# A change to a kernel

A Trainium2 kernel in raw Bass. Each change is traced through the code before it is run; then its result is given, and at the end why.

## The inputs

From the reference program:

~~~python
kernel_name = 'mk_xattn_seq_d1_seqx_r4_4a12cb'
~~~

The reference program's inputs, by name, type and shape:

~~~text
x: float32 [4, 512, 320]
ctx_2048: float32 [4, 512, 512]
fside_Bx4x4_0: float32 [4, 4, 4]
L0_xattn_w_q: float32 [320, 320]
L0_xattn_w_k: float32 [512, 320]
L0_xattn_w_v: float32 [512, 320]
L0_xattn_w_k_ip: float32 [512, 320]
L0_xattn_w_v_ip: float32 [512, 320]
L0_xattn_w_out: float32 [320, 320]
L0_xattn_b_out: float32 [320]
~~~

## The kernel

This version passes the check below. Parts that the changes do not touch are left out, as marked.

~~~python
import concourse.bass as bass
from concourse import mybir
from contextlib import ExitStack
def cross_attention_kernel(
    nc: bass.Bass,
    x: bass.AP,
    x_t: bass.AP,
    ctx_t: bass.AP,
    ctx_ip_t: bass.AP,
    bbox: bass.AP,
    w_q: bass.AP,
    w_k: bass.AP,
    w_v: bass.AP,
    w_k_ip: bass.AP,
    w_v_ip: bass.AP,
    w_out: bass.AP,
    b_out: bass.AP,
    grid: bass.AP,
    eye: bass.AP,
    out: bass.AP,
):
    fp32 = mybir.dt.float32
    f32r = mybir.dt.float32r
    ALU = mybir.AluOpType
    ACT = mybir.ActivationFunctionType
    AX = mybir.AxisListType
    B, S, D = x.shape
    C = ctx_t.shape[1]
    H, DH, NIP = 20, D // 20, 8
    T = ctx_t.shape[2] - NIP
    NEG = -10000.0
    GH = 4
    NG = H // GH
    NT = 4
    QT, KT = S // NT, T // NT
    HT = 128 // DH
    NC = C // 128
    TILES = [(t, min(128, D - 128 * t)) for t in range((D + 127) // 128)]
    ND = len(TILES)
    PARTS = 2
    PAIRS = [(0, 0), (0, 1), (1, 0)]
    SR = DH * len(PAIRS)
    HALF = 64
    RUN, AGAIN = (1, 0), (0, 2)
    FILLS = 2 * 2 * 2
    STEPS, SLOTS = NG * NT, GH
    UNITS = STEPS * SLOTS
    LEAD = 6
    WIDE = STEPS - LEAD + 1
    SCALE = float(DH) ** -0.5
    MIDDLE = [
        [("q", 0, 2)],
        [("q", 0, 1), ("k", 0, 1)],
        [("mt", 1, 1), ("k", 0, 2)],
        [("k", 0, 1), ("q", 1, 1)],
        [("q", 1, 2)],
        [("k", 1, 2)],
        [("mt", 2, 1), ("k", 1, 2)],
        [("pt", 0, 1), ("qk", 2, 2)],
        [("pt", 1, 1), ("qk", 2, 2)],
        [("oip", 0, 1), ("oip", 1, 1)],
        [("mt", 3, 1), ("oip", 2, 1), ("v", 0, 1)],
        [("v", 0, 3)],
        [("f", 0, 3), ("f", 1, 1)],
        [("f", 1, 2), ("v", 1, 2)],
        [("mt", 4, 1), ("v", 1, 2), ("v", 2, 1)],
        [("v", 2, 3), ("v", 3, 1)],
        [("v", 3, 3)],
        [("f", 2, 3), ("ipk", 0, 1)],
        [("mt", 0, 1), ("ipk", 1, 1)],
        [("f", 3, 3), ("ipt", 0, 1), ("ipt", 1, 1)],
    ]
    FIRST = [
        [("kip", 0, 1)],
        [("vip", 0, 4)],
        [("mt", 1, 1), ("ipk_first", 0, 1)],
        [("ipk_first", 1, 1), ("q", 0, 1)],
        [("q", 0, 2)],
        [("k", 0, 2)],
        [("mt", 2, 1), ("k", 0, 2)],
        [("ipt_first", 0, 1), ("ipt_first", 1, 1)],
        [("q", 1, 2)],
        [("q", 1, 1), ("k", 1, 1)],
        [("mt", 3, 1), ("k", 1, 2)],
        [("k", 1, 1), ("qk", 2, 1)],
        [("qk", 2, 2)],
        [("qk", 2, 1), ("v", 0, 2)],
        [("mt", 4, 1), ("v", 0, 2), ("v", 1, 1)],
        [("v", 1, 3)],
        [("v", 2, 3)],
        [("v", 2, 1), ("v", 3, 3)],
        [("mt", 0, 1), ("v", 3, 1), ("ipk", 0, 1), ("ipk", 1, 1)],
        [("ipt", 0, 1), ("ipt", 1, 1)],
    ]
    FINAL = [
        [], [], [("mt", 1, 1)], [],
        [("pt", 0, 1)],
        [("pt", 1, 1)],
        [("mt", 2, 1), ("oip", 0, 1)],
        [("oip", 1, 1)],
        [("oip", 2, 1)],
        [("f", 0, 3)],
        [("mt", 3, 1)],
        [("f", 1, 3)],
        [],
        [("f", 2, 3)],
        [("mt", 4, 1)],
        [("f", 3, 3)],
        [("pt_last", 0, 1)],
        [("den", NG - 2, 1), ("num", NG - 2, 1)],
        [("pt_last", 1, 1)],
        [],
    ]
    PIECES = {"q": ND, "k": NC, "qk": NC, "v": NC, "f": ND, "vip": NC}
    BEFORE_MX = [("q", 0), ("k", 0), ("q", 1), ("k", 1), ("qk", 2)]
    AHEAD = [[("v", 0, 4), ("v", 1, 4), ("v", 2, 2)]]
    WITH_MX = [[("v", 2, 1)], [("v", 2, 1)], [("v", 3, 1)], [("v", 3, 1)], [("v", 3, 1)], [("v", 3, 1)],
               [], [], [("mt", 0, 1)], [], [], []]
    WARM_UP = 6
    PROJ = [("q", 0), ("k", 0), ("q", 1), ("k", 1), ("qk", 2)]
    NP = len(PROJ)
    STORES = [1] * (NP - 1) + [2]
    def steps_of(b):
        return FIRST if b == 0 else FINAL if b == B - 1 else MIDDLE
    def pieces_of(steps):
        begun, found = {}, []
        for step in steps:
            found.append([])
            for kind, i, n in step:
                for _ in range(n):
                    c = begun.get((kind, i), 0)
                    begun[kind, i] = c + 1
                    found[-1].append(((kind, i), c))
        return found
    def is_end(task, c):
        return c == PIECES.get(task[0], 1) - 1
    def ends_of(b):
        found = {}
        for s, step in enumerate(pieces_of(steps_of(b))):
            for n, (task, c) in enumerate(step):
                if is_end(task, c):
                    late = n == len(step) - 1 and s < STEPS - 1
                    found.setdefault((s + 1, 1) if late else (s, SLOTS - 1), []).append(task)
        return found
    def batch_of(task, b):
        if task[0] == "kip":
            return 0
        if task[0] in ("q", "k", "qk", "v", "ipk", "ipt") or task == ("mt", 0):
            return b + 1
        return b - 1 if task[0] in ("pt", "oip", "f") else b
    PRO, EPI = "prologue", "epilogue"
    TURN = {}
    def take_turns():
        order = [(PRO, (task, c)) for task in BEFORE_MX for c in range(PIECES.get(task[0], 1))]
        order += [(PRO, piece) for step in pieces_of(AHEAD + WITH_MX) for piece in step]
        for b in range(B):
            order += [(b, piece) for step in pieces_of(steps_of(b)) for piece in step]
        order += [(EPI, (("oip", t), 0)) for t in range(ND)]
        held, used, since, ended = [None] * NW, [0] * NW, [-3, -2, -1], 0
        for n, (phase, (task, c)) in enumerate(order):
            if c == 0:
                bank = min((k for k in range(NW) if held[k] is None), key=lambda k: since[k])
                held[bank] = task
                TURN[phase, task] = [bank, used[bank], None]
                used[bank] += 1
            bank = TURN[phase, task][0]
            if is_end(task, c):
                ended += 1
                held[bank], since[bank] = None, n
                TURN[phase, task][2] = ended
    NW = 3
    take_turns()
    def done(phase, task):
        return TURN[phase, task][2]
    def made_in(b):
        return PRO if b == 0 else b - 1
    def phase_of_mt(n):
        b, g = n // NG, n % NG
        return (made_in(b), ("mt", 0)) if g == 0 else (b, ("mt", g))
    ctx = ExitStack()
    with ctx:
        def sb(name, shape, dt=fp32):
            return ctx.enter_context(nc.sbuf_tensor(name, shape, dt))
        def pb(name):
            return ctx.enter_context(nc.psum_tensor(name, [128, 512], fp32))
        def sem(name):
            return ctx.enter_context(nc.semaphore(name))
        wqd = sb("wqd", [128, ND, D])
        wkd = sb("wkd", [128, NC, D])
        wv = sb("wv", [128, NC, D])
        wo = sb("wo", [128, ND, D])
        wip = sb("wip", [128, NC, D])
        bias = sb("bias", [128, D])
        idf = sb("idf", [128, 128])
        pick = sb("pick", [128, 2, GH * DH])
# ... lines 196 to 204 left out
        P = sb("P", [KT, 2, GH, S])
# ... lines 206 to 217 left out
        kipp = sb("kipp", [128, PARTS, ND, B * NIP])
        kipb = sb("kipb", [128, ND, PARTS, B, 2 * HT * NIP])
        own = sb("own", [128, 2, HT])
        ipk = sb("ipk", [128, 2, S])
        vips = sb("vips", [B * NIP, D])
        vblocks = sb("vblocks", [128, B, ND, 128])
        vb = sb("vb", [128, ND, 128])
        ips = sb("ips", [128, NT, H * NIP])
        ipp = sb("ipp", [128, NT, H * NIP])
        ipmax = sb("ipmax", [128, NT * H])
        ipden = sb("ipden", [128, NT * H])
        pT = sb("pT", [128, 2, S])
        boxes = sb("boxes", [128, B, 4, 4])
        gxy = sb("gxy", [128, NT, 2])
        compared = sb("compared", [128, 4, B * NT * 4])
        anyin = sb("anyin", [128, B * NT])
        mask = sb("mask", [128, B, NT, NIP])
        parts_d = nc.dram_tensor("parts_scratch", [NP, PARTS * 128, S], fp32, kind="Internal").ap()
        vip_d = nc.dram_tensor("vip_scratch", [B * NIP, D], fp32, kind="Internal").ap()
        den_d = nc.dram_tensor("den_scratch", [NG, GH, S], fp32, kind="Internal").ap()
        st_bank = [pb(f"st_bank{i}") for i in range(2)]
        mx_bank = [pb(f"mx_bank{i}") for i in range(2)]
        pv_bank = pb("pv_bank")
        work = [pb(f"work{i}") for i in range(NW)]
        wide_bank = st_bank + mx_bank
        tail_bank = mx_bank + st_bank
        x_in, c_in, xres_in = sem("x_in"), sem("c_in"), sem("xres_in")
        wq_in, wk_in, wv_in, wo_in = sem("wq_in"), sem("wk_in"), sem("wv_in"), sem("wo_in")
        wip_in, eye_in, box_in, cip_in, bias_in = (sem("wip_in"), sem("eye_in"), sem("box_in"),
                                                   sem("cip_in"), sem("bias_in"))
        wq_dims, wk_dims, wip_dims = sem("wq_dims"), sem("wk_dims"), sem("wip_dims")
        zeroed_v, zeroed_p = sem("zeroed_v"), sem("zeroed_p")
        work_done = sem("work_done")
        work_free = [sem(f"work_free{i}") for i in range(NW)]
        first_part = [sem(f"first_part{i}") for i in range(NP)]
        parts_out = [sem(f"parts_out{i}") for i in range(NP)]
        stacked = [sem(f"stacked{t}") for t in range(ND)]
        values_made = sem("values_made")
        mx_done, mx_read = sem("mx_done"), sem("mx_read")
        m_rows = sem("m_rows")
        st_done, exp_done, pv_done = sem("st_done"), sem("exp_done"), sem("pv_done")
        og_made = sem("og_made")
        placed = [sem(f"placed{g}") for g in range(NG)]
        den_placed = [sem(f"den_placed{t}") for t in range(ND)]
        den_in = [sem("den_in_even"), sem("den_in_odd")]
        den_inv, den_out, normed = sem("den_inv"), sem("den_out"), sem("normed")
        own_made, kip_first, kip_parts, kip_made = sem("own_made"), sem("kip_first"), sem("kip_parts"), sem("kip_made")
        vip_out, vblocks_in, vb_made = sem("vip_out"), sem("vblocks_in"), sem("vb_made")
        box_step, mask_made = sem("box_step"), sem("mask_made")
# ... lines 267 to 275 left out
        def drained(phase, task):
            bank, uses, _ = TURN[phase, task]
            return work_free[bank], uses + 1
        def bank_of(phase, task):
            return work[TURN[phase, task][0]]
        def columns_by_dim(weights, ordered, t, odd):
            rows = TILES[t][1]
            n = rows // DH // 2
            at = slice(128 * t, 128 * t + rows)
            nch = ordered.shape[1]
            return (ordered[:, :, at].rearrange("p c (d two h) -> p two c d h", d=DH, h=n)[:, odd],
                    weights[:, 0:nch, at].rearrange("p c (h two d) -> p two c d h", two=2, d=DH)[:, odd])
        def scratch_of(kind, t):
            rows = TILES[t][1]
            if rows == 128:
                return parts_d[2 * t + kind], rows
            return parts_d[NP - 1, kind * PARTS * rows:(kind + 1) * PARTS * rows], rows
        def stores_of(i):
            for kind, t in ([(i % 2, i // 2)] if i < NP - 1 else [(0, ND - 1), (1, ND - 1)]):
                scratch, rows = scratch_of(kind, t)
                r = 0 if rows == 128 else kind * rows
                yield scratch[0:PARTS * rows].rearrange("(i r) s -> r i s", i=PARTS), parts[r:r + rows, i]
        def halves_of(kind, t):
            scratch, rows = scratch_of(kind, t)
            stack, width = (qst, S) if kind == 0 else (kst, T)
            pairs_of_heads = slice(t * HT // 2, (t * HT + rows // DH) // 2)
            for odd in range(2):
                source = scratch[0:PARTS * rows].rearrange("(r two h) s -> two r h s", two=2, h=rows // DH // 2)[odd]
                for slot, n in ((RUN[kind], PARTS), (AGAIN[kind], 1)):
                    at = odd * HALF + slot * DH
                    yield stack[at:at + n * DH, pairs_of_heads, :], source[0:n * DH, :, 0:width]
        @block.sync
        def _(sp):
            def load_x(b):
                for t, rows in TILES:
                    sp.dma_start(xT[0:rows, t, :], x_t[b, 128 * t:128 * t + rows]).then_inc(x_in, 16)
            def load_ctx(b):
                sp.dma_start(cT[:, :, :], ctx_t[b].rearrange("(c p) n -> p c n", p=128)).then_inc(c_in, 16)
            def store_parts(i, b):
                sp.wait_ge(*drained(made_in(b), PROJ[i]))
                if b > 0:
                    sp.wait_ge(stacked[i // 2], 16 * FILLS * b)
                for scratch, source in stores_of(i):
                    sp.dma_start(scratch, source).then_inc(parts_out[i], 16)
            def fill_stack(kind, t, b, units_done):
                tile = 2 * t + kind if t < ND - 1 else NP - 1
                sp.wait_ge(parts_out[tile], 16 * STORES[tile] * (b + 1))
                if units_done is None:
                    sp.wait_ge(zeroed_p, 2)
                else:
                    sp.wait_ge(st_done, units_done)
                for stack, source in halves_of(kind, t):
                    sp.dma_start(stack, source).then_inc(stacked[t], 16)
            def fill_stacks(t, b, units_done):
                fill_stack(0, t, b, units_done)
                fill_stack(1, t, b, units_done)
            def place_den(b, g):
                n = NG * b + g
                sp.wait_ge(og_made, n + 1)
                if n >= 2:
                    sp.wait_ge(den_out, 16 * (n - 1))
                sp.dma_start(denc[:, n % 2, :], og[DH:128:2 * DH, n % 2, :].rearrange("j (r w) -> j r w", r=128 // GH)).then_inc(den_in[n % 2], 16)
            def place_num(b, g):
                n = NG * b + g
                t, r = g // 2, (g % 2) * GH * DH
                if b > 0 and (b, ("oip", t)) in TURN:
                    sp.wait_ge(*drained(b, ("oip", t)))
                for j in range(GH):
                    sp.dma_start(num[r + j * DH:r + (j + 1) * DH, t, :], og[2 * DH * j:2 * DH * j + DH, n % 2, :]).then_inc(placed[g], 16)
            def load_residual(b):
                if b > 0:
                    sp.wait_ge(stored, 16 * NT * b)
                sp.dma_start(xres[:, :, :], x[b].rearrange("(n p) d -> p n d", p=QT)).then_inc(xres_in, 16)
            def store_output(b, i):
                sp.wait_ge(*drained(b + 1, ("f", i)))
                sp.dma_start(out[b, i * QT:(i + 1) * QT], ob[:, i]).then_inc(stored, 16)
            def store_ip_values():
                sp.wait_ge(*drained(0, ("vip", 0)))
                sp.dma_start(vip_d, vips[:, :]).then_inc(vip_out, 16)
            def lay_blocks(heads):
                sp.wait_ge(vip_out, 16)
                sp.wait_ge(zeroed_p, 3)
                for h in heads:
                    t, r = h // HT, h % (2 * HT) * NIP
                    sp.dma_start(vblocks[r:r + NIP, :, t, h % HT * DH:(h % HT + 1) * DH],
                                 vip_d.rearrange("(b k) c -> k b c", k=NIP)[:, :, h * DH:(h + 1) * DH]).then_inc(vblocks_in, 16)
            def place_last_group(b):
                n = NG * b + NG - 1
                place_den(b, NG - 1)
                for j in range(GH):
                    sp.dma_start(num[j * DH:(j + 1) * DH, ND - 1, :], og[2 * DH * j:2 * DH * j + DH, n % 2, :]).then_inc(placed[NG - 1], 16)
# ... lines 367 to 372 left out
            store_parts(0, 0)
            fill_stack(0, 0, 0, None)
            sp.wait_ge(stacked[0], 16 * FILLS)
            store_parts(2, 0)
# ... lines 377 to 413 left out
            for b in range(1, B - 1):
# ... lines 415 to 431 left out
                store_output(b - 1, 1)
                fill_stacks(1, b + 1, UNITS * b + 16 * SLOTS)
                place_den(b, 3)
                place_num(b, 3)
# ... lines 436 to 441 left out
            b = B - 1
            fill_stacks(2, b, UNITS * b)
            place_last_group(b - 1)
            place_den(b, 0)
# ... lines 446 to 462 left out
        def _(pe):
            def wait_drained(phase, tasks):
                for bank in range(NW):
                    counts = [drained(phase, task)[1] for task in tasks if TURN[phase, task][0] == bank]
                    if counts:
                        pe.wait_ge(work_free[bank], max(counts))
            def piece(which, c, b, phase):
                kind, i = which
                at, uses, _ = TURN[phase, which]
                bank = work[at]
                ends = is_end(which, c)
                if c == 0 and uses > 0:
                    pe.wait_ge(work_free[at], uses)
                if kind == "q":
                    if i == 0 and c == 0:
                        pe.wait_ge(x_in, 16 * ND * (b + 1))
                    last = nc.tensor.matmul(bank[:, :], wqd[:, c, 128 * i:128 * (i + 1)],
                                            xT[:, c, :], start=(c == 0), stop=ends)
                elif kind == "k":
                    if i == 0 and c == 0:
                        pe.wait_ge(c_in, 16 * (b + 1))
                    last = nc.tensor.matmul(bank[:, :], wkd[:, c, 128 * i:128 * (i + 1)],
                                            cT[:, c, :], start=(c == 0), stop=ends)
                elif kind == "qk":
                    if c < ND:
                        nc.tensor.matmul(bank[0:64, :], wqd[:, c, 128 * i:D], xT[:, c, :],
                                         start=(c == 0), stop=(c == ND - 1))
                    last = nc.tensor.matmul(bank[64:128, :], wkd[:, c, 128 * i:D], cT[:, c, :],
                                            start=(c == 0), stop=ends)
                elif kind == "v":
                    last = nc.tensor.matmul(bank[0:KT, 0:D], cT[:, c, i * KT:(i + 1) * KT], wv[:, c, :],
                                            start=(c == 0), stop=ends)
                elif kind == "mt":
                    n = NG * b + i
                    pe.wait_ge(mx_read, SLOTS * NT * (n + 1))
                    last = nc.tensor.transpose(bank[0:GH * NT, 0:128], mrow[:, n % 2, :], idf[:, :])
                elif kind in ("ipk", "ipk_first"):
                    if kind == "ipk_first" and i == 0:
                        pe.wait_ge(kip_made, PARTS * ND)
                    wait_drained(made_in(b), [("q", 0), ("q", 1)] if i == 0 else [("qk", 2)])
                    tiles = (0, 1) if i == 0 else (2,)
                    for m, (pq, pk) in enumerate(PAIRS):
                        for t in tiles:
                            rows = TILES[t][1]
                            cols = 128 if rows == 128 else rows // DH * NIP
                            last = nc.tensor.matmul(bank[0:cols, :], kipb[0:rows, t, pk, b, 0:cols].bitcast(f32r),
                                                    parts[0:rows, 2 * t, pq, :].bitcast(f32r),
                                                    start=(m == 0 and t == tiles[0]),
                                                    stop=(m == len(PAIRS) - 1 and t == tiles[-1]))
                elif kind in ("ipt", "ipt_first"):
                    wait_drained(phase, [(kind.replace("ipt", "ipk"), j) for j in range(2)])
                    for n in (2 * i, 2 * i + 1):
                        at = n % 2 * H * NIP
                        nc.tensor.transpose(bank[:, at:at + 128], ipk[:, 0, n * QT:(n + 1) * QT], idf[:, :])
                        last = nc.tensor.transpose(bank[:, at + 128:at + H * NIP], ipk[0:H * NIP - 128, 1, n * QT:(n + 1) * QT],
                                                   idf[0:H * NIP - 128, 0:H * NIP - 128])
                elif kind in ("pt", "pt_last"):
                    pe.wait_ge(ip_probs, b + 1)
                    cols = min(128, H * NIP - 128 * i)
                    for n in range(NT):
                        last = nc.tensor.transpose(bank[0:cols, n * QT:(n + 1) * QT],
                                                   ipp[:, n, 128 * i:128 * i + cols], idf[:, :])
                elif kind == "oip":
                    if i == 0:
                        if phase == EPI:
                            wait_drained(B - 1, [("pt_last", 0), ("pt_last", 1)])
                        else:
                            wait_drained(phase, [("pt", 0), ("pt", 1)])
                        pe.wait_ge(vb_made, b + 1)
                    last = nc.tensor.matmul(bank[0:TILES[i][1], :], vb[:, i, 0:TILES[i][1]], pT[:, i // 2, :],
                                            start=True, stop=True)
                elif kind == "f":
                    if i == 0 and c == 0:
                        pe.wait_ge(wo_in, 16 * ND)
                        wait_drained(phase, [("oip", t) for t in range(ND)])
                    last = nc.tensor.matmul(bank[:, 0:D], oT[:, c, i * QT:(i + 1) * QT], wo[:, c, :],
                                            start=(c == 0), stop=ends)
                elif kind in ("den", "num"):
                    n = NG * b + i
                    pe.wait_ge(og_made, n + 1)
                    pe.wait_ge(pick_made, 1)
                    last = nc.tensor.matmul(bank[64:64 + GH * DH, :], pick[:, 1 if kind == "den" else 0, :],
                                            og[:, n % 2, :], start=True, stop=True)
                elif kind == "kip":
                    pe.wait_ge(cip_in, 16)
                    pe.wait_ge(wip_dims, 2 * ND)
                    for t, rows in TILES:
                        for cc in range(NC):
                            last = nc.tensor.matmul(bank[0:rows, t * B * NIP:(t + 1) * B * NIP],
                                                    wipd[:, cc, 128 * t:128 * t + rows], cipT[:, cc, :],
                                                    start=(cc == 0), stop=(cc == NC - 1))
                elif kind == "vip":
                    if c == 0:
                        pe.wait_ge(wip_in, 32)
                    last = nc.tensor.matmul(bank[0:B * NIP, 0:D], cipT[:, c, :], wip[:, c, :],
                                            start=(c == 0), stop=ends)
                if ends:
                    last.then_inc(work_done, 1)
            def st(b, s, j, wide, first_wide):
                g, kt = s // NT, s % NT
                h = g * GH + j
                i = UNITS * b + s * SLOTS + j
                if kt == 0 and j == 0:
                    pe.wait_ge(m_rows, 16 * (NG * b + g + 1))
                if first_wide and j >= 2:
                    pe.wait_ge(mx_read, UNITS * (b + 1))
                elif wide and not first_wide:
                    pe.wait_ge(exp_done, i - 3)
                elif i >= 2:
                    pe.wait_ge(exp_done, i - 1)
                bank = wide_bank[j] if wide else st_bank[j % 2]
                at = j % 2 * HALF
                nc.tensor.matmul(bank[0:KT, :], kst[at:at + SR + 1, h // 2, kt * KT:(kt + 1) * KT].bitcast(f32r),
                                 qst[at:at + SR + 1, h // 2, :].bitcast(f32r),
                                 start=True, stop=True).then_inc(st_done, 1)
            def mx(b, u, j):
                g, n = u // NT, u % NT
                h = g * GH + (j ^ 1)
                i = UNITS * b + u * SLOTS + j
                if n == 0 and j == 0 and g % 2 == 0:
                    pe.wait_ge(stacked[g // 2], 16 * FILLS * (b + 1))
                if i >= 2:
                    pe.wait_ge(mx_read, i - 1)
                at = h % 2 * HALF
                nc.tensor.matmul(mx_bank[j % 2][:, 0:T], qst[at:at + SR, h // 2, n * QT:(n + 1) * QT].bitcast(f32r),
                                 kst[at:at + SR, h // 2, :].bitcast(f32r),
                                 start=True, stop=True).then_inc(mx_done, 1)
            def pv(b, s):
                g, kt = s // NT, s % NT
                if kt == 0:
                    pe.wait_ge(values_made, NG * b + g + 1)
                    if NG * b + g > 0:
                        pe.wait_ge(og_made, NG * b + g)
                pe.wait_ge(exp_done, UNITS * b + (s + 1) * SLOTS)
                for j in range(GH):
                    last = nc.tensor.matmul(pv_bank[32 * j:32 * (j + 1), :], vaug[:, kt, g * GH + j, :],
                                            P[:, s % 2, j, :], start=(kt == 0), stop=(kt == NT - 1))
                last.then_inc(pv_done, 1)
            def before(b, s):
                if s > 0:
                    pv(b, s - 1)
                elif b > 0:
                    pv(b - 1, STEPS - 1)
            def iteration(b):
                has_next = b < B - 1
                pieces = pieces_of(steps_of(b))
                for s in range(STEPS):
                    wide = not has_next and s >= WIDE
                    u = s + LEAD
                    for first in range(0, SLOTS, 2):
                        for j in (first, first + 1):
                            st(b, s, j, wide, wide and s == WIDE)
                            if u < STEPS:
                                mx(b, u, j)
                            elif has_next:
                                mx(b + 1, u - STEPS, j)
                        if first == (2 if wide else 0):
                            before(b, s)
                            early = 2 if pieces[s] and pieces[s][0][0][0] == "mt" else 1
                            for which, c in pieces[s][:early]:
                                piece(which, c, batch_of(which, b), b)
                    for which, c in pieces[s][early:]:
                        piece(which, c, batch_of(which, b), b)
            pe.wait_ge(zeroed_v, 1)
            for _ in range(WARM_UP):
                nc.tensor.matmul(work[2][:, :], pT[:, 1, 0:128], pT[:, 1, :], start=True, stop=True)
            pe.wait_ge(zeroed_v, 5)
            for which in BEFORE_MX:
                if which[0] in ("q", "qk"):
                    pe.wait_ge(wq_dims, 2 * (which[1] + 1))
                if which[0] in ("k", "qk"):
                    pe.wait_ge(wk_dims, 2 * (which[1] + 1))
                for c in range(PIECES[which[0]]):
                    piece(which, c, 0, PRO)
            pe.wait_ge(wv_in, 16)
            for which, c in pieces_of(AHEAD)[0]:
                piece(which, c, 0, PRO)
            for p, pieces in enumerate(pieces_of(AHEAD + WITH_MX)[1:]):
                for j in (p % 2 * 2, p % 2 * 2 + 1):
                    mx(0, p // 2, j)
                for which, c in pieces:
                    piece(which, c, 0, PRO)
            for b in range(B):
                iteration(b)
            piece(("oip", 0), 0, B - 1, EPI)
            pv(B - 1, STEPS - 1)
            piece(("oip", 1), 0, B - 1, EPI)
            pe.wait_ge(og_made, NG * B)
            pe.wait_ge(pick_made, 1)
            nc.tensor.matmul(pv_bank[0:GH * DH, :], pick[:, 1, :], og[:, (NG * B - 1) % 2, :],
                             start=True, stop=True).then_inc(picked, 1)
            piece(("oip", 2), 0, B - 1, EPI)
            wait_drained(EPI, [("oip", 0)])
            nc.tensor.matmul(bank_of(EPI, ("oip", 0))[0:GH * DH, :], pick[:, 0, :], og[:, (NG * B - 1) % 2, :],
                             start=True, stop=True).then_inc(picked, 1)
            pe.wait_ge(mx_read, UNITS * B)
            pe.wait_ge(exp_done, UNITS * B)
            def tail_project(i, t):
                return nc.tensor.matmul(tail_bank[i][:, 0:D], oT[:, t, i * QT:(i + 1) * QT], wo[:, t, :],
                                        start=(t == 0), stop=(t == ND - 1))
            for i in range(NT):
                tail_project(i, 0)
            wait_drained(EPI, [("oip", 1)])
            for i in range(NT):
                tail_project(i, 1)
# ... lines 668 to 670 left out
        def _(act):
            def copy_out(dst, src, phase, which):
                nc.scalar.activation(dst, src, ACT.Copy).then_inc(drained(phase, which)[0], 1)
            def task(which, b, phase):
                kind, i = which
                if kind in ("oip", "f", "den", "num", "pt_last"):
                    return
                bank = bank_of(phase, which)
                act.wait_ge(work_done, done(phase, which))
                if which in PROJ:
# ... lines 681 to 683 left out
                    nc.scalar.activation(parts[:, n, 0, :].bitcast(f32r), bank[:, :], ACT.Copy).then_inc(first_part[n], 1)
                elif kind == "v":
                    if i == 0 and b > 0:
                        act.wait_ge(values_made, NG * b)
                    copy_out(vst[:, i, :], bank[0:KT, 0:D], phase, which)
                elif kind == "mt":
                    n = NG * b + i
                    if n > 0:
                        act.wait_ge(m_rows, 16 * n)
                    copy_out(mT[:, :].bitcast(f32r), bank[0:GH * NT, 0:128], phase, which)
                    put_maxima(i, phase, which)
                elif kind in ("ipk", "ipk_first"):
                    if b > 0:
                        earlier = (0, ("ipt_first", 1)) if b == 1 else (b - 2, ("ipt", 1))
                        act.wait_ge(work_done, done(*earlier))
                    rows = 128 if i == 0 else H * NIP - 128
                    nc.scalar.activation(ipk[0:rows, i, :], bank[0:rows, :], ACT.Copy,
                                         scale=SCALE).then_inc(drained(phase, which)[0], 1)
                elif kind in ("ipt", "ipt_first"):
                    if b > 0:
                        act.wait_ge(ip_masked, b)
                    copy_out(ips[:, 2 * i:2 * i + 2, :], bank[:, 0:2 * H * NIP].rearrange("p (n c) -> p n c", n=2), phase, which)
                elif kind == "pt":
                    cols = min(128, H * NIP - 128 * i)
                    copy_out(pT[0:cols, i, :], bank[0:cols, :], phase, which)
                elif kind == "kip":
                    w = B * NIP
                    nc.scalar.activation(kipf[:, 0:2, :], bank[:, 0:2 * w].rearrange("p (t m) -> p t m", t=2),
# ... lines 712 to 716 left out
                    nc.scalar.activation(kipp[0:64, 0, 2, :].bitcast(f32r), kipf[0:64, 2, :], ACT.Copy).then_inc(kip_first, 1)
                elif kind == "vip":
                    copy_out(vips[:, :], bank[0:B * NIP, 0:D], phase, which)
            def put_maxima(g, phase, which):
                act.wait_ge(*drained(phase, which))
                act.dma_start(qst[SR:128:HALF, g * GH // 2:(g + 1) * GH // 2, :].rearrange("o h s -> o (h s)"),
                              mT[:, :]).then_inc(m_rows, 16)
            def exp(b, s, j, wide):
                i = UNITS * b + s * SLOTS + j
                act.wait_ge(st_done, i + 1)
                step = STEPS * b + s
                if j == 0 and step >= 2:
                    act.wait_ge(pv_done, step - 1)
                bank = wide_bank[j] if wide else st_bank[j % 2]
                nc.scalar.activation(P[:, s % 2, j, :], bank[0:KT, :], ACT.Exp,
                                     scale=SCALE).then_inc(exp_done, 1)
            def take_output(b, g):
                n = NG * b + g
                act.wait_ge(pv_done, NT * (n + 1))
                if n >= 2:
                    earlier = n - 2
                    act.wait_ge(den_in[earlier % 2], 16 * (earlier // 2 + 1))
                    act.wait_ge(placed[earlier % NG], 16 * GH * (earlier // NG + 1))
                nc.scalar.activation(og[:, n % 2, :], pv_bank[:, :], ACT.Copy).then_inc(og_made, 1)
            def iteration(b):
                has_next = b < B - 1
                tasks = ends_of(b)
                for s in range(STEPS):
                    wide = not has_next and s >= WIDE
                    for j in range(SLOTS):
                        exp(b, s, j, wide)
                        if j == (3 if wide else 1) and s % NT == 0:
                            if s > 0:
                                take_output(b, s // NT - 1)
                            elif b > 0:
                                take_output(b - 1, NG - 1)
                        for which in tasks.get((s, j), []):
                            task(which, batch_of(which, b), b)
                        if (s, j) == (12, 0):
                            act.wait_ge(ip_shifted, b + 1)
                            nc.scalar.activation(ipp[:, :, :], ipp[:, :, :], ACT.Exp).then_inc(ip_exp, 1)
                if not has_next:
                    take_output(b, NG - 1)
            act.dma_start(wk[:, :, :], w_k.rearrange("(c p) d -> p c d", p=128)).then_inc(wk_in, 16)
            act.dma_start(boxes[:, :, :, :].rearrange("p b m c -> p (b m c)"),
                          bbox.rearrange("b m c -> (b m c)").unsqueeze(0).broadcast_to([128, B * 16])).then_inc(box_in, 16)
            act.dma_start(gxy[:, :, :], grid.rearrange("(n p) c -> p n c", p=QT)).then_inc(box_in, 16)
            act.wait_ge(wq_in, 32)
            act.wait_ge(zeroed_v, 5)
            for t in range(ND):
                for odd in range(2):
                    ordered, natural = columns_by_dim(wq, wqd, t, odd)
                    nc.scalar.activation(ordered, natural, ACT.Copy).then_inc(wq_dims, 1)
            tasks = BEFORE_MX + [which for step in pieces_of(AHEAD + WITH_MX) for which, c in step if is_end(which, c)]
            for which in tasks:
                task(which, 0, PRO)
# ... lines 773 to 784 left out
        def _(dve):
            def task(which, b, phase):
                kind, i = which
                if kind not in ("q", "k", "qk", "oip", "f", "den", "num", "pt_last"):
                    return
                bank = bank_of(phase, which)
                free = drained(phase, which)[0]
                if which in PROJ:
                    p = PROJ.index(which)
                    dve.wait_ge(first_part[p], b + 1)
                    nc.vector.tensor_tensor(parts[:, p, 1, :].bitcast(f32r), bank[:, :], parts[:, p, 0, :],
                                            ALU.subtract).then_inc(free, 1)
                    return
                dve.wait_ge(work_done, done(phase, which))
                if kind == "oip":
                    rows = TILES[i][1]
                    dve.wait_ge(normed, ND * b + i + 1)
                    nc.vector.tensor_tensor(oT[0:rows, i, :], bank[0:rows, :], num[0:rows, i, :],
                                            ALU.add).then_inc(free, 1)
                elif kind == "f":
                    if i == 0:
                        dve.wait_ge(res_made, b + 1)
                    nc.vector.tensor_tensor(ob[:, i, :], bank[:, 0:D], xres[:, i, :], ALU.add).then_inc(free, 1)
                elif kind == "pt_last":
                    cols = min(128, H * NIP - 128 * i)
                    nc.vector.tensor_copy(pT[0:cols, i, :], bank[0:cols, :]).then_inc(free, 1)
                elif kind == "den":
                    nc.vector.reciprocal(tail_inv[64:128, :], bank[64:128, :]).then_inc(free, 1)
                elif kind == "num":
                    dve.wait_ge(*drained(phase, ("den", i)))
                    nc.vector.tensor_tensor(num[64:128, i // 2, :], bank[64:128, :], tail_inv[64:128, :],
                                            ALU.mult).then_inc(free, 1)
            def row_max(b, u, j):
                n = u % NT
                group = NG * b + u // NT
                i = UNITS * b + u * SLOTS + j
                if n == 0 and j == 0 and group >= 2:
                    dve.wait_ge(work_done, done(*phase_of_mt(group - 2)))
                dve.wait_ge(mx_done, i + 1)
                head = j ^ 1
                at = (head % 2 * 2 + head // 2) * NT + n
                nc.vector.tensor_reduce(mrow[:, group % 2, at:at + 1].bitcast(f32r), mx_bank[j % 2][:, 0:T],
                                        axis=AX.X, op=ALU.max).then_inc(mx_read, 1)
            def lay_values(b, g):
                if g == 0:
                    for i in range(NT):
                        dve.wait_ge(*drained(made_in(b), ("v", i)))
                if b == 0:
                    dve.wait_ge(zeroed_p, 4)
                else:
                    dve.wait_ge(pv_done, STEPS * (b - 1) + NT * (g + 1))
                nc.vector.tensor_copy(
                    vaug[:, :, g * GH:(g + 1) * GH, 0:DH],
                    vst[:, :, g * GH * DH:(g + 1) * GH * DH].rearrange("p n (h d) -> p n h d", d=DH)).then_inc(values_made, 1)
            def invert_den(b, g):
                n = NG * b + g
                dve.wait_ge(den_in[n % 2], 16 * (n // 2 + 1))
                nc.vector.reciprocal(denc[:, n % 2, :], denc[:, n % 2, :]).then_inc(den_inv, 1)
            def finish_image_keys():
                dve.wait_ge(kip_first, 3)
                nc.vector.tensor_tensor(kipp[:, 1, 0:2, :].bitcast(f32r), kipf[:, 0:2, :], kipp[:, 0, 0:2, :],
                                        ALU.subtract).then_inc(kip_parts, 1)
                nc.vector.tensor_tensor(kipp[0:64, 1, 2, :].bitcast(f32r), kipf[0:64, 2, :], kipp[0:64, 0, 2, :],
                                        ALU.subtract).then_inc(kip_parts, 1)
            def spread_image_keys():
                dve.wait_ge(kip_parts, 2)
                dve.wait_ge(own_made, 2)
                dve.wait_ge(zeroed_p, 6)
                for t, rows in TILES:
                    n, at = rows // DH, 64 * (t % 2)
                    whose = own[0:rows, 0 if rows == 128 else 1, 0:n].unsqueeze(1).unsqueeze(3).broadcast_to([rows, B, n, NIP])
                    for i in range(PARTS):
                        nc.vector.tensor_tensor(
                            kipb[0:rows, t, i, :, at:at + n * NIP].rearrange("p b (h k) -> p b h k", k=NIP).bitcast(f32r),
                            kipp[0:rows, i, t, :].rearrange("p (b k) -> p b k", k=NIP).unsqueeze(2).broadcast_to([rows, B, n, NIP]),
                            whose, ALU.mult).then_inc(kip_made, 1)
            LAY = [{(19, j): j for j in range(NG - 1)}, {(17, 0): 0, (17, 2): 1, (18, 2): 2, (19, 0): 3}]
            def iteration(b):
                has_last, has_next = b > 0, b < B - 1
                tasks = ends_of(b)
                for s in range(STEPS):
                    for j in range(SLOTS):
                        u = s + LEAD
                        if u < STEPS:
                            row_max(b, u, j)
                        elif has_next:
                            row_max(b + 1, u - STEPS, j)
                        for which in tasks.get((s, j), []):
                            task(which, batch_of(which, b), b)
                        if (s, j) == (1, 2) and not has_last:
                            finish_image_keys()
                        if (s, j) == (1, 3) and not has_last:
                            spread_image_keys()
                        if (s, j) == (1, 0) and has_last:
                            lay_values(b, NG - 1)
                        if has_next and (s, j) in LAY[has_last]:
                            lay_values(b + 1, LAY[has_last][s, j])
                        if (s, j) == (2, 0) and has_last:
                            invert_den(b - 1, NG - 1)
                        if (s % NT, j) == (2, 0) and s > 2 and (has_next or s < 18):
# ... lines 885 to 924 left out
            nc.vector.tensor_scalar(mask_rows[:, :, 0:4], anyin[:, :].unsqueeze(2).broadcast_to([128, B * NT, 4]),
                                    NEG, None, ALU.mult).then_inc(mask_made, 1)
            dve.wait_ge(eye_in, 16)
            nc.vector.tensor_copy(pick[:, :, :].rearrange("p c (j d) -> p c j d", j=GH),
# ... lines 929 to 945 left out
            def tail_invert(i):
                q = slice(i * QT, (i + 1) * QT)
                nc.vector.reciprocal(tail_inv[0:rows, q], den_bank[0:rows, q]).then_inc(tail_inverted, 1)
            def tail_heads(i):
                q = slice(i * QT, (i + 1) * QT)
                dve.wait_ge(tail_inverted, i + 1)
                nc.vector.tensor_tensor(tail_num[0:rows, q], num_bank[0:rows, q], tail_inv[0:rows, q],
                                        ALU.mult).then_inc(tail_normed, 1)
                dve.wait_ge(tail_normed, i + 1)
                nc.vector.tensor_tensor(oT[0:rows, ND - 1, q], bank_of(EPI, ("oip", ND - 1))[0:rows, q],
                                        tail_num[0:rows, q], ALU.add).then_inc(tail_made, 1)
            def tail_output(i):
                dve.wait_ge(tail_f, i + 1)
                nc.vector.tensor_tensor(ob[:, i, :], tail_bank[i][:, 0:D], xres[:, i, :], ALU.add).then_inc(tail_ob, 1)
# ... lines 960 to 964 left out
            dve.wait_ge(picked, 2)
            dve.wait_ge(work_done, done(EPI, ("oip", ND - 1)))
            tail_heads(0)
            tail_invert(1)
# ... lines 969 to 979 left out
        def _(pool):
            def spread_den(b, g):
                n = NG * b + g
                t, r = g // 2, (g % 2) * GH * DH
                pool.wait_ge(den_inv, n + 1)
                pool.dma_start(den_d[g].rearrange("j (r w) -> j r w", r=128 // GH), denc[:, n % 2, :]).then_inc(den_out, 16)
                pool.wait_ge(den_out, 16 * (n + 1))
                if b > 0:
                    pool.wait_ge(normed, ND * (b - 1) + t + 1)
                pool.dma_start(den[r:r + GH * DH, t, :],
                               den_d[g].unsqueeze(1).broadcast_to([GH, DH, S])).then_inc(den_placed[t], 16)
            def normalise(b, t):
                rows = TILES[t][1]
                groups = range(2 * t, min(2 * t + 2, NG))
                for g in groups:
                    pool.wait_ge(placed[g], 16 * GH * (b + 1))
                pool.wait_ge(den_placed[t], 16 * len(groups) * (b + 1))
                nc.gpsimd.tensor_tensor(out=num[0:rows, t], in0=num[0:rows, t], in1=den[0:rows, t],
                                        op=ALU.mult).then_inc(normed, 1)
            def add_bias(b):
                pool.wait_ge(xres_in, 16 * (b + 1))
                nc.gpsimd.tensor_tensor(out=xres[:, :, :], in0=xres[:, :, :],
                                        in1=bias[:, :].unsqueeze(1).broadcast_to([128, NT, D]),
                                        op=ALU.add).then_inc(res_made, 1)
            heads = ipp[:, :, :].rearrange("p n (h k) -> p (n h) k", k=NIP)
            def mask_scores(b):
                for i in range(2):
                    pool.wait_ge(*(drained(0, ("ipt_first", i)) if b == 0 else drained(b - 1, ("ipt", i))))
                if b > 0:
                    pool.wait_ge(work_done, done(b, ("pt", 1)))
                for n in range(NT):
                    last = nc.gpsimd.tensor_tensor(
                        out=ipp[:, n].rearrange("p (h k) -> p h k", k=NIP),
                        in0=ips[:, n].rearrange("p (h k) -> p h k", k=NIP),
                        in1=mask[:, b, n, :].unsqueeze(1).broadcast_to([128, H, NIP]), op=ALU.add)
                last.then_inc(ip_masked, 1)
            def shift(b):
                pool.wait_ge(ip_max, b + 1)
                nc.gpsimd.tensor_tensor(out=heads, in0=heads, in1=ipmax[:, :].unsqueeze(2).broadcast_to([128, NT * H, NIP]),
                                        op=ALU.subtract).then_inc(ip_shifted, 1)
            def probabilities(b):
                pool.wait_ge(ip_inv, b + 1)
                nc.gpsimd.tensor_tensor(out=heads, in0=heads, in1=ipden[:, :].unsqueeze(2).broadcast_to([128, NT * H, NIP]),
                                        op=ALU.mult).then_inc(ip_probs, 1)
            def lay_ip_values(b):
                if b == 0:
                    pool.wait_ge(vblocks_in, 16 * H)
                else:
                    pool.wait_ge(work_done, done(b, ("oip", 2)))
                nc.gpsimd.tensor_copy(vb[:, :, :], vblocks[:, b, :, :]).then_inc(vb_made, 1)
            def iteration(b):
# ... lines 1031 to 1074 left out
_INS = ['fside_Bx4x4_0', 'L0_xattn_w_q', 'L0_xattn_w_k', 'L0_xattn_w_v',
        'L0_xattn_w_k_ip', 'L0_xattn_w_v_ip', 'L0_xattn_w_out', 'L0_xattn_b_out']
def kernel(**inputs):
# ... lines 1078 to 1083 left out
    def give(name, a):
        arrays[name] = a
        args.append(nc.dram_tensor(name, a.shape, _mybir.dt.from_np(a.dtype), kind="ExternalInput").ap())
# ... lines 1087 to 1096 left out
    def line(n):
        c = _np.arange(n, dtype=_np.float32) * (_np.float32(1) / _np.float32(n - 1))
        c[-1] = 1
        return c
# ... lines 1101 to 1105 left out
    args.append(nc.dram_tensor("out_0_dram", shape, _mybir.dt.float32, kind="ExternalOutput").ap())
# ... lines 1107 to 1110 left out
~~~

## The check

Each version is built for the chip and then run in the instruction-level simulator with its race detector on. The run must end, and the outputs must be finite and agree with the reference within bounds. A version can fail by a data race, a semaphore race, a deadlock, NaN or inf, wrong values, a read of memory that it has not written, or a refusal by the build. The simulator fills memory that was never written with NaN and refuses most reads of bytes that still belong to an earlier tile. The race detector takes semaphore waits and drains, with what follows from them, as order. Queue order serves between TensorE's matmuls and transposes, except in the row-tile case below; on another engine it does not order a compute instruction's write after an earlier compute instruction's read, whatever the distance. It also counts as data races, when nothing orders them, two engines on one PSUM bank and 32-partition quadrant, reads included; two matmuls from different row tiles of one tiling mode into one bank and quadrant; and two Pool instructions in which different Q7 cores both read or both write the same 16 partitions, the cores being counted from each operand's start partition. A wait on an engine's compute instruction covers its earlier compute instructions. Most reads of SBUF or PSUM bytes last written under another tensor's name are refused, padding included.

## Change 1, to the kernel above

~~~diff
--- before.py
+++ after.py
@@ -46,7 +46,6 @@
     STEPS, SLOTS = NG * NT, GH
     UNITS = STEPS * SLOTS
     LEAD = 6
-    WIDE = STEPS - LEAD + 1
     SCALE = float(DH) ** -0.5
     MIDDLE = [
         [("q", 0, 2)],
@@ -93,19 +92,19 @@
         [("ipt", 0, 1), ("ipt", 1, 1)],
     ]
     FINAL = [
-        [], [], [("mt", 1, 1)], [],
-        [("pt", 0, 1)],
-        [("pt", 1, 1)],
-        [("mt", 2, 1), ("oip", 0, 1)],
+        [], [("pt", 0, 1)], [("mt", 1, 1)], [("pt", 1, 1)],
+        [("oip", 0, 1)],
         [("oip", 1, 1)],
+        [("mt", 2, 1)],
         [("oip", 2, 1)],
-        [("f", 0, 3)],
-        [("mt", 3, 1)],
-        [("f", 1, 3)],
-        [],
-        [("f", 2, 3)],
-        [("mt", 4, 1)],
-        [("f", 3, 3)],
+        [("f", 0, 1)],
+        [("f", 0, 2)],
+        [("mt", 3, 1), ("f", 1, 1)],
+        [("f", 1, 2)],
+        [("f", 2, 1)],
+        [("f", 2, 2)],
+        [("mt", 4, 1), ("f", 3, 1)],
+        [("f", 3, 2)],
         [("pt_last", 0, 1)],
         [("den", NG - 2, 1), ("num", NG - 2, 1)],
         [("pt_last", 1, 1)],
@@ -159,7 +158,10 @@
         held, used, since, ended = [None] * NW, [0] * NW, [-3, -2, -1], 0
         for n, (phase, (task, c)) in enumerate(order):
             if c == 0:
-                bank = min((k for k in range(NW) if held[k] is None), key=lambda k: since[k])
+                free = range(1 if phase == B - 1 else NW)
+                if phase == B - 1 and not LENT:
+                    LENT.extend(used)
+                bank = min((k for k in free if held[k] is None), key=lambda k: (phase == EPI and k != task[1], since[k]))
                 held[bank] = task
                 TURN[phase, task] = [bank, used[bank], None]
                 used[bank] += 1
@@ -168,7 +170,7 @@
                 ended += 1
                 held[bank], since[bank] = None, n
                 TURN[phase, task][2] = ended
-    NW = 3
+    NW, LENT = 3, []
     take_turns()
     def done(phase, task):
         return TURN[phase, task][2]
@@ -239,7 +241,7 @@
         mx_bank = [pb(f"mx_bank{i}") for i in range(2)]
         pv_bank = pb("pv_bank")
         work = [pb(f"work{i}") for i in range(NW)]
-        wide_bank = st_bank + mx_bank
+        wide_bank = st_bank + work[1:]
         tail_bank = mx_bank + st_bank
         x_in, c_in, xres_in = sem("x_in"), sem("c_in"), sem("xres_in")
         wq_in, wk_in, wv_in, wo_in = sem("wq_in"), sem("wk_in"), sem("wv_in"), sem("wo_in")
@@ -558,15 +560,15 @@
                                             start=(c == 0), stop=ends)
                 if ends:
                     last.then_inc(work_done, 1)
-            def st(b, s, j, wide, first_wide):
+            def st(b, s, j, wide):
                 g, kt = s // NT, s % NT
                 h = g * GH + j
                 i = UNITS * b + s * SLOTS + j
                 if kt == 0 and j == 0:
                     pe.wait_ge(m_rows, 16 * (NG * b + g + 1))
-                if first_wide and j >= 2:
-                    pe.wait_ge(mx_read, UNITS * (b + 1))
-                elif wide and not first_wide:
+                if wide and s == 0 and j >= 2:
+                    pe.wait_ge(work_free[j - 1], LENT[j - 1])
+                elif wide and s > 0:
                     pe.wait_ge(exp_done, i - 3)
                 elif i >= 2:
                     pe.wait_ge(exp_done, i - 1)
@@ -607,18 +609,19 @@
                 has_next = b < B - 1
                 pieces = pieces_of(steps_of(b))
                 for s in range(STEPS):
-                    wide = not has_next and s >= WIDE
                     u = s + LEAD
                     for first in range(0, SLOTS, 2):
                         for j in (first, first + 1):
-                            st(b, s, j, wide, wide and s == WIDE)
+                            st(b, s, j, not has_next)
                             if u < STEPS:
                                 mx(b, u, j)
                             elif has_next:
                                 mx(b + 1, u - STEPS, j)
-                        if first == (2 if wide else 0):
+                        if first == 0:
                             before(b, s)
                             early = 2 if pieces[s] and pieces[s][0][0][0] == "mt" else 1
+                            if not has_next:
+                                early = 0
                             for which, c in pieces[s][:early]:
                                 piece(which, c, batch_of(which, b), b)
                     for which, c in pieces[s][early:]:
@@ -742,10 +745,9 @@
                 has_next = b < B - 1
                 tasks = ends_of(b)
                 for s in range(STEPS):
-                    wide = not has_next and s >= WIDE
                     for j in range(SLOTS):
-                        exp(b, s, j, wide)
-                        if j == (3 if wide else 1) and s % NT == 0:
+                        exp(b, s, j, not has_next)
+                        if j == 1 and s % NT == 0:
                             if s > 0:
                                 take_output(b, s // NT - 1)
                             elif b > 0:
~~~

### Trace

1. The hunks in order.
   - `WIDE` goes.
   - `FINAL` is re-timed.
   - `take_turns` confines phase B-1 to work bank 0, records `LENT = used`, and steers epilogue `oip t` to bank t.
   - `NW, LENT = 3, []`.
   - `wide_bank = st_bank + work[1:]`.
   - `st` is wide for the whole last batch, with new waits.
   - PE `iteration` puts `before` at `first == 0` and sets `early = 0` in the last batch.
   - ACT `exp` uses the same banks, and `take_output` is always at j == 1.

2. Names. `LENT` is bound before `take_turns()` is called. Both printed users of `WIDE` are rewritten. `work[1:]` has two banks since NW = 3, so `wide_bank` has four. `pb` banks are [128, 512] fp32, and `bank[0:KT, :]` fits. No space changes.

3. Can the allocator run out with one bank? ND = 3 (three oip tiles, the last of 64 rows), and `f` has 3 pieces. FINAL runs pt0, mt1, pt1, oip0, oip1, mt2, oip2, f0 (1+2), mt3, f1 (1+2), f2 (1+2), mt4, f3 (1+2), pt_last0, den, num, pt_last1. Each task ends before the next begins: f0 ends in step 9, mt3 begins in step 10 and f1 after it. `min` never sees an empty set, and no f accumulation is interrupted by another matmul in bank 0.

4. Handing over banks 1 and 2. `LENT` is copied at the first c == 0 of phase B-1. Every task of phase B-2 has ended by then (ipt 0 and 1 in step 19). `st(B-1, 0, 2)` waits `work_free[1] >= LENT[1]` and j = 3 waits `work_free[2] >= LENT[2]`. One increment per use makes these the last drains. Could that drain lie beyond the wait? `ends_of` puts step 19 tasks at (19, 3) of iteration B-2, ahead of any final-batch exp on ACT or any row_max of iteration B-1 on DVE. Closed.

5. Reuse of the four score banks. At s = 0, j = 0 waits `exp_done >= i - 1`, which covers unit i-2, the previous user of st_bank[0]; j = 1 likewise. From s = 1, `exp_done >= i - 3` covers unit i-4, the previous user of `wide_bank[j]`. ACT reads the same `wide_bank[j]` after `st_done >= i + 1`. Each bank keeps one parity, so `at` is always 0 for work[1] and always 64 for work[2]; neither mixes row tiles without a drain between.

6. Does anything else touch work[1] or work[2] in phase B-1? All printed accesses go through `TURN` and land in bank 0. In the epilogue, oip0 takes bank 0, then `pv(B-1, STEPS - 1)` waits `exp_done >= UNITS * B`, and only then do oip1 and oip2 write banks 1 and 2. `work_free[1] >= LENT[1]` alone would not protect the last exp read; the pv wait does. The `num` pick goes into oip0's bank after `wait_drained(EPI, [("oip", 0)])`.

7. Maxima timing. Group g is complete after u = 4g+3, issued at s = 4g-3: s = 1, 5, 9, 13. The mt tasks sit in steps 2, 6, 10, 14. ACT drains them at (3,1), (7,1), (10,3), (14,3), while st needs them at s = 4, 8, 12, 16. `row_max` of group 4 at s = 10 waits for mt2, issued in step 6.

8. Deadlock through the single bank: each piece waits for its predecessor's drain.
   - mt2 (PE, end of step 6) needs the oip1 drain on DVE at (6,1). DVE before it needs mx(12, 0..1), issued in step 6, and `invert_den(b, 0)`, fed by ACT (4,1).
   - f0 (end of step 8) needs the oip2 drain at (8,1).
   - mt3 (end of step 10) needs the f0 drain: two pieces, the last at n = 1, so DVE (10,1). The mx it needs are issued. `invert_den(b, 1)` at (10,0) needs ACT (8,1).
   - f1's first piece needs ACT (10,3), whose exp uses st(10,3), issued before the pieces because `early = 0`.
   - f2 needs DVE (12,1), mt4 needs DVE (14,1), f3 needs ACT (14,3).
   - num needs the den drain at DVE (17,3); pt_last0 drains at (17,1).

   Every required drain is at or before the point PE has already fed.

9. Earlier demands on Pool. pt0 now waits `ip_probs >= B-1` in step 1. Might `probabilities(B-2)` sit in Pool behind `spread_den(B-2, NG-1)`, which needs DVE (2,0) of the last batch? That would close a cycle, since DVE (2,0) needs mx of step 2. Pool's iteration is left out. The printed lines weigh against it: ACT does the exp at (12,0) of the same iteration, and pt_last0 in step 16 needs `probabilities(B-1)` before the last group is even finished. If the iteration is common to all batches, probabilities(b) lies inside iteration b.

10. The oip drains move from (7,1), (8,1), (9,1) to (5,1), (6,1), (8,1), and wait `normed` up to 3(B-1). The last needs `invert_den(b-1, NG-1)` at (2,0) and SP's `place_last_group(b - 1)`, both early. `spread_den(b, 0)` itself waits for `normalise(b-1, 0)`, so that precedes it. `vb_made >= B-1` needs oip2 of phase B-2, from its step 10. The f drains stay at (10,1), (12,1), (14,1), (16,1), so SP's `store_output` order meets the same times.

11. SBUF reuse. The pt copy into `pT` waits `work_done` past the previous oip reads. `mask_scores(B-1)` waits for pt1 before rewriting `ipp`. The oip drain writes `oT` after `work_done` covers the f3 of phase B-2. `place_num(b, g)` waits for the oip drain that reads `num`. The `num` task waits for den's drain before reading `tail_inv`. All hold at the new times.

12. Semaphore order. `work_free[0]` is incremented by both ACT and DVE, but each next task starts on PE after the previous increment and is drained after `work_done`, so increments are totally ordered. `work_free[1]` and `work_free[2]` get no increment between LENT and the epilogue.

13. `take_output` at (16,1). It waits for pv(15), now issued after st(16,1) at `first == 0`, which needs only exps up to s = 15. Exp at (16,2) and (16,3) is not needed. pv(16) waits `og_made`, produced at that same (16,1). No cycle.

14. Weighing. No fault is met in the printed lines. The riskiest new access is the score matmuls in work[1] and work[2]: entry is closed by the `LENT` wait and exit by pv's `exp_done` wait. The remaining doubt is a deadlock through the unprinted Pool order, with pt0 in step 1. The forecast is a pass.

Verdict before the run: it passes the check (chance of passing: 85 in 100).

### Result

The version passed the check. It also gave the right result on a Trainium2 chip.

## Why change 1 passed

A near version failed with a data race:

~~~text
PsumBankConflict: PSUM bank conflict (core 0): Activation READ(work1) and the earlier PE WRITE(work1) both use PSUM bank 6, partitions 0-31, and nothing orders them: the earlier instruction is PE instruction #1294 and engine Activation is only synchronized with PE instructions through #1292.
Prior Instruction I-2765 :  PE Matmult wait:S[vb_made]>=4 out=[dt.float32@work1_set:[[512, 128], [1, 512]]] in=[dt.float32@pT_set:[[1024, 128], [1, 512]], dt.float32@vb_set:[[384, 128], [1, 128]]] start_tensor_calc=True stop_tensor_calc=True tile_size=(128, 128) tile_position=(0, 0)  update:S[work_done]++1
[cut]
~~~

From that version to this one:

~~~diff
--- before.py
+++ after.py
@@ -162,5 +162,5 @@
                 if phase == B - 1 and not LENT:
                     LENT.extend(used)
-                bank = min((k for k in free if held[k] is None), key=lambda k: since[k])
+                bank = min((k for k in free if held[k] is None), key=lambda k: (phase == EPI and k != task[1], since[k]))
                 held[bank] = task
                 TURN[phase, task] = [bank, used[bank], None]
~~~

The weakest point is the end of the last batch, when banks lent to the scores return to output work. The last exps at j = 2 and j = 3 read `work1` and `work2`. PE then issues `piece(("oip", 0), 0, B - 1, EPI)` before `pv(B - 1, STEPS - 1)`, and that `pv` is the first on PE to wait for all the exps, through `exp_done`. The wait on `work_free` in `piece` cannot help, because that semaphore gets no increment while the bank is lent to the exps.

The key `(phase == EPI and k != task[1], since[k])` sends oip 0 to bank 0, which held no scores. Oip 1 and oip 2 reach banks 1 and 2 after the `pv`.

The near version sorted by `since[k]` alone. Bank 0 had served the whole last batch, so the longest-idle bank, 1, went to oip 0. The message shows this: a PE Matmult with `wait:S[vb_made]`, reading `vb_set` and `pT_set` and writing `work1`, which nothing orders against an Activation read of `work1`. That read is likely the last exp at j = 2, since the message does not name the instruction.

The deciding rule is in the message: two engines on one PSUM bank and partitions with no order between them. The Trainium skill's PSUM page gives the same hazard as a hardware error on trn2.

The trace in hindsight. The forecast was right. Step 6 decided it: oip0 takes bank 0, `pv` waits `exp_done >= UNITS * B`, and only then are banks 1 and 2 written. It also saw that the `LENT` count alone would not protect the last exp read, which is what the near version's run bears out.

Step 9 rested on Pool's left-out iteration, and steps 8 and 10 partly on left-out DVE and SP lines. The pass settles the deadlock doubt over pt0 in step 1 for the simulated run, and the right result on the chip shows that it finished there too.

To carry over. When a kernel lends PSUM banks to another use and takes them back, find the first write after the return and check that a wait that covers the borrower's reads precedes it. A free-count semaphore that gets no increment while the banks are lent does not cover those reads, and a bank chosen by a least-recently-used key can change which write comes first.
